# A change to a kernel

A Trainium2 kernel in raw Bass. Each change is traced through the code before it is run; then its result is given, and at the end why.

## The inputs

The reference program's inputs, by name, type and shape:

~~~text
L0_attn_x: float32 [4, 512, 256]
L0_attn_W_xproj: float32 [96, 256]
L0_attn_W_dt: float32 [256, 64]
L0_attn_b_dt: float32 [256]
L0_attn_A_log: float32 [256, 16]
L0_attn_D_param: float32 [256]
L0_ffn_gate_w: float32 [16, 256]
L0_ffn_expert_gate_up: float32 [16, 352, 256]
L0_ffn_expert_down: float32 [16, 256, 176]
L0_ffn_shared_gate_up: float32 [1408, 256]
L0_ffn_shared_down: float32 [256, 704]
L0_ffn_shared_gate_vec: float32 [1, 256]
L1_attn_in_proj_w: float32 [1344, 256]
L1_attn_conv_w: float32 [768, 4]
L1_attn_conv_b: float32 [768]
L1_attn_dt_bias: float32 [64]
L1_attn_A_log: float32 [64]
L1_attn_D: float32 [64]
L1_attn_norm_w: float32 [512]
L1_attn_out_proj_w: float32 [256, 512]
L1_ffn_gate_w: float32 [16, 256]
L1_ffn_w1: bfloat16 [16, 176, 256]
L1_ffn_w2: bfloat16 [16, 256, 176]
L1_ffn_w3: bfloat16 [16, 176, 256]
L1_ffn_sw1: bfloat16 [352, 256]
L1_ffn_sw2: bfloat16 [256, 352]
L1_ffn_sw3: bfloat16 [352, 256]
~~~

## The kernel

This version passes the check below. Parts that the changes do not touch are left out, as marked.

~~~python
from contextlib import ExitStack
import numpy as np
import concourse.bass as bass
from concourse import mybir
F32 = mybir.dt.float32
BF16 = mybir.dt.bfloat16
F16 = mybir.dt.float16
I32 = mybir.dt.int32
U32 = mybir.dt.uint32
ALU = mybir.AluOpType
ACT = mybir.ActivationFunctionType
X = mybir.AxisListType.X
P = 128
NB, L, D = 4, 512, 256
T = NB * L
TT = T // P
KD = D // P
E = 16
FI = 176
# ... lines 20 to 28 left out
NT0, NT1 = tiles_of(K0), tiles_of(K1)
MAXT = NT0 + AHEAD
# ... lines 31 to 34 left out
class Tally:
    def __init__(self, sem):
        self.sem, self.n, self.base = sem, 0, 0
    def done(self, ins):
        ins.then_inc(self.sem, 1)
        self.n += 1
        return self.now
    @property
    def now(self):
        return self.base + self.n
    def enter(self, i, per):
        self.start, self.per = self.n, per
        self.base, self.n = self.start + i * per, 0
    def leave(self, count):
        assert self.n == self.per, (self.n, self.per)
        self.base, self.n = 0, self.start + count * self.per
def build(nc, a, out):
    with ExitStack() as ctx:
        _program(nc, a, out, ctx)
def _program(nc, a, out, ctx):
    def sem(name):
# ... lines 56 to 61 stand in the diff
    before = sb("before", [P, P])
    iota = sb("iota", [P, P])
    iota128 = sb("iota128", [P, E])
    token_id = sb("token_id", [P, TT])
    not_first = sb("not_first", [P, E, TT])
    x0 = sb("x0", [P, TT, D])
    xnT = sb("xnT", [P, KD, T])
    stats = sb("stats", [P, TT, 6])
    ln = sb("ln", [P, 6, TT])
    token_i = sb("token_i", [P, MAXT], I32)
    to_i = sb("to_i", [P, MAXT], I32)
    slot_w = sb("slot_w", [P, 5])
    past_end = sb("past_end", [P, 1])
    expert_i = sb("expert_i", [P, MAXT], I32)
    xg = sb("xg", [P, 5, D + E])
    xgT = sb("xgT", [P, 2, KD, P])
    act_t = sb("act_t", [P, 2, FI])
# ... lines 79 to 84 stand in the diff
    gu1_f = nc.dram_tensor("gu1_f", (E, D, 2 * FI), F32).ap()
    down1_f = nc.dram_tensor("down1_f", (E, FI, D), F32).ap()
    w_cast, cleared = sem("w_cast"), sem("cleared")
    consts_ready = sem("consts_ready")
    x_loaded = sem("x_loaded")
    out_stored = sem("out_stored")
    vec, sca, poo = Tally(sem("vec")), Tally(sem("sca")), Tally(sem("poo"))
    waits_apart = sem("waits_apart")
    def apart(eng):
        eng.sem_inc(waits_apart, 1)
    once = {n: sem(n) for n in ("rms_in", "rms_out", "score_in", "score_out", "mask_ready", "onehots", "tokens")}
    class Layer:
        def __init__(self, l):
            self.rms_in, self.rms_out, self.xn_rows = once["rms_in"], once["rms_out"], sem(f"xn_rows{l}")
# ... lines 99 to 111 left out
            self.hT_ready, self.y_full, self.y_ready = sem(f"hT_ready{l}"), sem(f"y_full{l}"), sem(f"y_ready{l}")
# ... lines 113 to 118 left out
    ly = [Layer(0), Layer(1)]
    def shared_done(l):
        return NB * 4 + SH_BANKS[l]
    def layernorm_vector(v, l, xn):
        s = ly[l]
# ... lines 124 to 146 left out
        for t in range(TT):
            nc.vector.tensor_scalar(xn[:, t, :], x0[:, t, :], mean[:, t:t + 1], r[:, t:t + 1],
                                    ALU.subtract, ALU.mult).then_inc(s.xn_rows, 1)
    def layernorm_scalar(act, l):
        s = ly[l]
# ... lines 152 to 159 left out
    def layernorm_tensor(pe, l, xn):
        s = ly[l]
        if l == 0:
            pe.wait_ge(consts_ready, 1)
        for g in range(KD * TT // 4):
            k, q = g % KD, g // KD
            pe.wait_ge(s.xn_rows, 4 * q + 4)
# ... lines 167 to 171 left out
    def layernorm_sync(sp, l, xn):
        s = ly[l]
        sp.wait_ge(s.xn_rows, TT)
        sp.dma_start(xn_d[l].rearrange("(t p) d -> p t d", p=P)[:, :, 0:D], xn[:, :, :]).then_inc(s.xn_stored, 16)
    def clear_sums(sp):
        sp.wait_ge(consts_ready, 1)
        for to in (sum1_d, sum0_d[1]):
            sp.dma_start(to.rearrange("(t p) d -> p t d", p=P), yo[:, 0:1, :].to_broadcast([P, TT + 1, D])).then_inc(cleared, 16)
        sp.dma_start(sum0_d[0][T:, :], yo[:, 0, :]).then_inc(cleared, 16)
    def combine_store(sp, l, m):
        sp.wait_ge(ly[l].combined, 1)
        sp.wait_ge(ly[l].xn_stored, 16)
        sp.dma_start(xn_d[l].rearrange("(t p) d -> p t d", p=P)[:, :, D:], m["combine"]).then_inc(ly[l].xn_stored, 16)
    def route_tensor(pe, l, K, wr, nr, m):
        s = ly[l]
        NT = (NT0, NT1)[l] + AHEAD
# ... lines 188 to 206 left out
    def route_logits_tensor(pe, l, wr):
        s = ly[l]
# ... lines 209 to 216 left out
    def route_by_token_tensor(pe, l, m):
        s = ly[l]
# ... lines 219 to 222 left out
    def route_ranks_tensor(pe, l, m):
        s = ly[l]
# ... lines 225 to 228 left out
    def route_tokens_tensor(pe, l, K, m):
        s = ly[l]
        NT = (NT0, NT1)[l] + AHEAD
# ... lines 232 to 236 left out
    def route_scalar(act, l, m):
        s = ly[l]
        act.wait_ge(s.score_in, l + 1)
        nc.scalar.activation(m["score"], m["score"], ACT.Exp, scale=(1.0, -1.0)[l]).then_inc(s.score_out, 1)
    def route_rows_of_logits_vector(v, l, m):
        s = ly[l]
        v.wait_ge(s.logits, 1)
        nc.vector.tensor_copy(m["wide"], bank[:, 6, :]).then_inc(s.logits, 1)
    def route_scores_vector(v, l, nr, m):
        s = ly[l]
# ... lines 247 to 251 left out
        if l == 0:
            vec.done(nc.vector.tensor_reduce(m["mx"], logits[:, :, 0:E], X, ALU.max))
            v.wait_ge(vec.sem, vec.now)
            nc.vector.tensor_tensor(score, logits[:, :, 0:E], m["mx"].unsqueeze(2).to_broadcast([P, TT, E]),
# ... lines 256 to 258 left out
    def route_top_vector(v, l, m):
        s = ly[l]
# ... lines 261 to 278 left out
    def route_mask_vector(v, l, K, m):
        s = ly[l]
        score, chosen = m["score"], m["chosen"]
        v.wait_ge(vec.sem, vec.now)
        vec.done(nc.vector.tensor_tensor(score, score, m["mx"].unsqueeze(2).to_broadcast([P, TT, E]), ALU.mult))
        flat = chosen.rearrange("p t k e -> p (t k) e")
        vec.done(nc.vector.tensor_tensor(flat, m["idx"].rearrange("p t k -> p (t k)").unsqueeze(2).to_broadcast([P, TT * K, E]),
                                         iota[:, None, 0:E].to_broadcast([P, TT * K, E]), ALU.is_equal))
# ... lines 287 to 291 left out
    def route_count_vector(v, l, m):
        s = ly[l]
# ... lines 294 to 300 left out
        vec.done(nc.vector.tensor_tensor(m["cmp"], incl[:, :, TT - 1:TT].to_broadcast([P, E, E]),
                                         iota128[:, None, :].to_broadcast([P, E, E]), ALU.is_gt))
# ... lines 303 to 309 left out
    def route_tiles_vector(v, l, m):
        NT = (NT0, NT1)[l] + AHEAD
        pos = m["pos"]
        v.wait_ge(vec.sem, vec.now)
        vec.done(nc.vector.tensor_tensor(m["q_cmp"], m["tile_end"].unsqueeze(1).to_broadcast([P, NT, E]),
                                         iota[:, 0:NT, None].to_broadcast([P, NT, E]), ALU.is_le))
        vec.done(nc.vector.scalar_tensor_tensor(pos, m["ntile"].unsqueeze(2).to_broadcast([P, E, TT]), float(P), pos,
# ... lines 317 to 319 left out
    def route_slots_vector(v, l, K, m):
        NT = (NT0, NT1)[l] + AHEAD
# ... lines 322 to 339 left out
    def route_rows_vector(v, l, K, m, n0, n1):
        v.wait_ge(vec.sem, vec.now)
        n = n1 - n0
        vec.done(nc.vector.tensor_tensor(m["row_1h"][:, n0:n1, :], m["row_f"][:, n0:n1].unsqueeze(2).to_broadcast([P, n, P]),
                                         iota[:, None, :].to_broadcast([P, n, P]), ALU.is_equal))
    def route_tile_rows_vector(v, l, K, m, n0, n1):
        NT = (NT0, NT1)[l] + AHEAD
        v.wait_ge(vec.sem, vec.now)
        n = n1 - n0
        vec.done(nc.vector.tensor_tensor(m["tile_1h"][:, n0:n1, :], m["tile_f"][:, n0:n1].unsqueeze(2).to_broadcast([P, n, NT]),
                                         iota[:, None, 0:NT].to_broadcast([P, n, NT]), ALU.is_equal))
    def route_token_rows_vector(v, l, K, m, t0, t1):
        s = ly[l]
        NT = (NT0, NT1)[l] + AHEAD
        v.wait_ge(vec.sem, vec.now)
        by_token = m["tile_1h"].rearrange("p (t k) q -> p t (k q)", k=K)[:, t0:t1, :]
        last = nc.vector.tensor_tensor(by_token, by_token, token_id[:, t0:t1, None].to_broadcast([P, t1 - t0, K * NT]), ALU.mult)
        if t1 == TT:
            vec.done(last)
            v.wait_ge(vec.sem, vec.now)
            v.sem_inc(s.onehots, 1)
        else:
            vec.done(last)
    def route_index_vector(v, l, m):
        s = ly[l]
        NT = (NT0, NT1)[l] + AHEAD
# ... lines 366 to 370 left out
    def route_vector(v, l, K, nr, m):
        s = ly[l]
        NT = (NT0, NT1)[l] + AHEAD
# ... lines 374 to 377 left out
        if l == 0:
            vec.done(nc.vector.tensor_reduce(m["mx"], logits[:, :, 0:E], X, ALU.max))
            v.wait_ge(vec.sem, vec.now)
            nc.vector.tensor_tensor(score, logits[:, :, 0:E], m["mx"].unsqueeze(2).to_broadcast([P, TT, E]),
# ... lines 382 to 400 left out
        vec.done(nc.vector.tensor_tensor(score, score, m["mx"].unsqueeze(2).to_broadcast([P, TT, E]), ALU.mult))
        chosen = m["chosen"]
        flat = chosen.rearrange("p t k e -> p (t k) e")
        vec.done(nc.vector.tensor_tensor(flat, idx.rearrange("p t k -> p (t k)").unsqueeze(2).to_broadcast([P, TT * K, E]),
                                         iota[:, None, 0:E].to_broadcast([P, TT * K, E]), ALU.is_equal))
# ... lines 406 to 417 left out
        vec.done(nc.vector.tensor_tensor(m["cmp"], incl[:, :, TT - 1:TT].to_broadcast([P, E, E]),
                                         iota128[:, None, :].to_broadcast([P, E, E]), ALU.is_gt))
# ... lines 420 to 426 left out
        vec.done(nc.vector.tensor_tensor(m["q_cmp"], m["tile_end"].unsqueeze(1).to_broadcast([P, NT, E]),
                                         iota[:, 0:NT, None].to_broadcast([P, NT, E]), ALU.is_le))
        v.wait_ge(vec.sem, vec.now)
        vec.done(nc.vector.tensor_reduce(m["q_sum"], m["q_cmp"], X, ALU.add))
        vec.done(nc.vector.scalar_tensor_tensor(pos, m["ntile"].unsqueeze(2).to_broadcast([P, E, TT]), float(P), pos,
# ... lines 432 to 452 left out
        vec.done(nc.vector.tensor_tensor(m["row_1h"], m["row_f"].unsqueeze(2).to_broadcast([P, n, P]),
                                         iota[:, None, :].to_broadcast([P, n, P]), ALU.is_equal))
        vec.done(nc.vector.tensor_tensor(m["tile_1h"], m["tile_f"].unsqueeze(2).to_broadcast([P, n, NT]),
                                         iota[:, None, 0:NT].to_broadcast([P, n, NT]), ALU.is_equal))
        v.wait_ge(vec.sem, vec.now)
        by_token = m["tile_1h"].rearrange("p (t k) q -> p t (k q)", k=K)
        nc.vector.tensor_tensor(by_token, by_token,
                                token_id[:, :, None].to_broadcast([P, TT, K * NT]), ALU.mult).then_inc(s.onehots, 1)
# ... lines 461 to 465 left out
    def route_memory(scr, l, K, nr):
        NT = (NT0, NT1)[l] + AHEAD
# ... lines 468 to 498 left out
    def shared_tensor(pe, l, F, sg, su, sd, shT):
        s = ly[l]
# ... lines 501 to 520 left out
    def shared_scalar(act, l, F, th, beside=None):
        s = ly[l]
# ... lines 523 to 534 left out
    def shared_vector(v, l, F, th, shT, scale, beside=None):
        s = ly[l]
# ... lines 537 to 561 left out
    def shared_up_tensor(pe, l, F, sg, su, n):
        s = ly[l]
# ... lines 564 to 571 left out
    def shared_down_tensor(pe, l, F, sd, shT, c, j):
        s = ly[l]
# ... lines 574 to 581 left out
    def shared_tanh(act, l, th, n):
        s = ly[l]
# ... lines 584 to 586 left out
    def shared_silu(v, l, th, shT, n):
        s = ly[l]
# ... lines 589 to 594 left out
    def shared_add(v, l, scale, c, j):
        s = ly[l]
# ... lines 597 to 604 left out
    UN = N0 * 4
    with ExitStack() as c0:
# ... lines 607 to 637 left out
        after = M0 + m0["words"]
        assert TT * D <= M0 and after + TT * E <= (KD * 2 * FI + 2 * D) * E
# ... lines 640 to 642 left out
        s = ly[0]
# ... lines 644 to 650 left out
        hc_ready, y_added = sem("hc_ready"), [sem(f"y_added{bp}") for bp in range(2)]
# ... lines 652 to 672 left out
        def side_scalar(act, n):
# ... lines 674 to 676 left out
            elif n >= 2 * NB:
                c, hf = divmod(n - 2 * NB, 2)
                at = slice(c * 512, (c + 1) * 512)
# ... lines 680 to 683 left out
        def side_vector(v, n):
            if NB <= n < 2 * NB:
                at = slice((n - NB) * 512, (n - NB + 1) * 512)
# ... lines 687 to 698 left out
            elif n >= 2 * NB:
                c, hf = divmod(n - 2 * NB, 2)
                at = slice(c * 512, (c + 1) * 512)
# ... lines 702 to 738 left out
        def phase0_scalar(act):
# ... lines 740 to 755 left out
            for bp in range(2):
                for hf in range(2):
                    at = slice(bp * LB, (bp + 1) * LB)
                    nc.scalar.activation(dx[:, hf, at], dx[:, hf, at], ACT.Ln, bias=1.0).then_inc(z_log, 1)
        def phase0_vector(v):
# ... lines 761 to 804 left out
            for j in range(4):
                bp, hf = divmod(j, 2)
                at = slice(bp * LB, (bp + 1) * LB)
# ... lines 808 to 814 left out
        TICKS0 = UN * UNIT
        assert TICKS0 >= TILE * (NT0 + 2)
# ... lines 817 to 819 left out
        def unit_views(u):
            n, bp, hf = u // 4, u // 2 % 2, u % 2
            return n, hf, slice(bp * LB, (bp + 1) * LB)
# ... lines 823 to 826 left out
        def rows_product(pe, row, first, pair, full):
            bp = pair % 2
            for f in range(2):
                at = slice(bp * LB + f * 512, bp * LB + f * 512 + 512)
                last = nc.tensor.matmul(bank[:, first + f, :], pick[:, row:row + 1].to_broadcast([96, P]), parts[:, at],
# ... lines 832 to 837 left out
        def c_product(pe, pair):
            if pair:
                pe.wait_ge(hc_ready, 2 * pair)
# ... lines 841 to 854 left out
        def hid_transposes(pe, q):
            pe.wait_ge(s.hid_ready, q + 1)
            if q:
                pe.wait_ge(s.y_ready, q)
# ... lines 859 to 867 left out
        def layer0_tensor(pe):
# ... lines 869 to 872 left out
            for t in range(TICKS0):
                q, part = divmod(t, TILE)
                pair = (t + 1) // (2 * UNIT)
                if t % (2 * UNIT) == 2 * UNIT - 1 and pair < UN // 2:
                    b_product(pe, pair)
                if part == 1 and q < NT0:
                    hid_transposes(pe, q)
                if part == 1 and q + 2 < NT0:
# ... lines 881 to 883 left out
                if part == 0 and q + 1 < NT0:
                    gate_up(pe, q + 1)
                if part == 2 and q < NT0:
# ... lines 887 to 899 left out
        def gate_tanh(act, q):
            act.wait_ge(s.gu_full, q + 1)
            nc.scalar.activation(act_t[:, q % 2, :], bank[:, GB + q % 2, 0:FI], ACT.Tanh, scale=0.5).then_inc(s.tanh_ready, 1)
# ... lines 903 to 905 left out
        def y_copy(act, q):
            act.wait_ge(s.y_full, q + 1)
            if q > 4:
                act.wait_ge(s.added[(q - 5) % 2], 16 * ((q - 5) // 2 + 1))
            nc.scalar.activation(yo[:, q % 5, :], bank[:, HY, 0:D], ACT.Copy, scale=slot_w[:, q % 5:q % 5 + 1]).then_inc(s.y_ready, 1)
        def layer0_scalar(act):
            act.wait_ge(neg_a, 2)
            act.wait_ge(cleared, 48)
            act.wait_ge(delta_ready, 1)
            decay(act, 0)
            act.wait_ge(s.sh_out, NB * 4)
            for hf in range(2):
                nc.scalar.activation(y[:, :, hf, :], xnT[:, hf, :].rearrange("p (b t) -> p b t", t=LB), ACT.Copy, scale=d_par[:, hf:hf + 1]).then_inc(y_init, 1)
# ... lines 919 to 924 stand in the diff
                q, part = divmod(t, TILE)
                if part == 0 and q + 1 < NT0:
                    gate_tanh(act, q + 1)
                if part == 1 and q < NT0:
                    hT_copy(act, q)
                if part == 1 and q + 2 < NT0:
                    xT_copy(act, q + 2)
                if part == 2 and q < NT0:
                    y_copy(act, q)
                if t % UNIT == 0 and t // UNIT + 1 < UN:
                    decay(act, t // UNIT + 1)
        def silu(v, q):
            v.wait_ge(s.tanh_ready, q + 1)
            first = vec.done(nc.vector.scalar_tensor_tensor(act_t[:, q % 2, :], act_t[:, q % 2, :], 1.0, bank[:, GB + q % 2, 0:FI], ALU.add, ALU.mult))
            v.wait_ge(vec.sem, first)
            nc.vector.scalar_tensor_tensor(hid[:, q % 2, :], act_t[:, q % 2, :], 0.5, bank[:, GB + q % 2, FI:2 * FI],
# ... lines 941 to 943 left out
        def layer0_vector(v):
            for t in range(TICKS0):
# ... lines 946 to 948 left out
                if part == 2 and q + 1 < NT0:
# ... lines 950 to 966 left out
                if t % UNIT == 2:
                    v.wait_ge(c_full, pair + 1)
                    v.wait_ge(da_free, u + 1)
                    nc.vector.tensor_tensor(h, h, both(CROW), ALU.mult).then_inc(hc_ready, 1)
        def add_scan(pool, pair):
            pool.wait_ge(hc_ready, 2 * pair + 2)
# ... lines 973 to 976 left out
        def scatter_add(pool, q):
            pool.wait_ge(s.y_ready, q + 1)
# ... lines 979 to 987 left out
        def layer0_pool(pool):
# ... lines 989 to 995 left out
            for t in range(TICKS0 + 1):
# ... lines 997 to 999 left out
                if part == 0 and q + 6 < NT0:
                    gather(pool, q + 6)
                if part == 2 and 1 <= q <= NT0:
# ... lines 1003 to 1006 left out
        def sums0_load(sp):
            for k in range(2):
                sp.wait_ge(s.added[k], 16 * (NT0 // 2))
            for b in range(NB):
                rows = slice(4 * b, 4 * b + 4)
                for to, src in zip((odd_sum, x0), sum0_d[::-1]):
                    sp.dma_start(to[:, rows, :], src[b * L:(b + 1) * L, :].rearrange("(t p) d -> p t d", p=P)).then_inc(x_back[b], 16)
        def scan_out_tensor(pe):
            pe.wait_ge(s.y_ready, NT0)
            for t in range(TT):
                if t % 8 == 0:
                    pe.wait_ge(y_added[t // 8], 16 * (UN // 4))
# ... lines 1019 to 1022 left out
                nc.tensor.matmul(bank[:, XB + t % 4, 0:D], ident[:, :], odd_sum[:, t, :], start=True, stop=False)
                for hf in range(2):
                    last = nc.tensor.matmul(bank[:, XB + t % 4, hf * P:(hf + 1) * P], y[:, t // 8, hf, t % 8 * P:(t % 8 + 1) * P], ident[:, :],
                                            start=False, stop=(hf == 1))
                last.then_inc(yT_full, 1)
        def scan_out_vector(v):
            for t in range(TT):
                v.wait_ge(yT_full, t + 1)
                if t % 4 == 0:
                    v.wait_ge(x_back[t // 4], 32)
                nc.vector.tensor_tensor(x0[:, t, :], bank[:, XB + t % 4, 0:D], x0[:, t, :], ALU.add).then_inc(yT_free, 1)
                if t:
                    v.wait_ge(yT_free, t)
# ... lines 1036 to 1042 stand in the diff
    HP = HEADS // 2
    CH = L // Q
    PAIRS = CH // 2
    WF, WR = KD * 2 * FI + 2 * D, 3
    with ExitStack() as c1a, ExitStack() as c1:
        q1 = ly[1]
        w_in = sb("w_in", [P, KD, DI + C1], F32, c1)
        w_dt1 = sb("w_dt1", [P, KD, 2, HP], F32, c1)
        w_out = sb("w_out", [P, G1, D], F32, c1)
        norm_w = sb("norm_w", [P, G1], F32, c1)
        d_head = sb("d_head", [P, G1], F32, c1)
        conv_w = sb("conv_w", [P, C1 // P, 4], F32, c1)
        conv_b = sb("conv_b", [P, C1 // P], F32, c1)
        dt_b = sb("dt_b", [P, 2], F32, c1)
        a1 = sb("a1", [P, 2], F32, c1)
        SEG = Q + 24 + 6
        seg_l = sb("seg_l", [SEG, 2, G1, P], BF16, c1)
        xpad = sb("xpad", [P, 2, 3 + L], F32, c1)
        crow = sb("crow", [SEG, 2, HP, Q], BF16, c1)
        xq = sb("xq", [P, 2, HP // 2, 3, 2, HD], F32, c1)
        xd = sb("xd", [P, 2, HP, HD], F32, c1)
        w_dt_raw = xd[:, :, :, :].rearrange("p a n d -> p (a n d)")[:, 0:KD * 6 * HP].rearrange("p (k n) -> p k n", k=KD)
# ... lines 1065 to 1074 left out
        hg = areaD[:, 2048:4096].rearrange("p (g t) -> p g t", g=G1)
# ... lines 1076 to 1079 left out
        assert TT * D + m1["words"] + TT * E <= 11776
# ... lines 1081 to 1088 left out
        restart = sb("restart", [P, L], F32, c1a)
# ... lines 1090 to 1092 left out
        xb = sb("xb", [P, 2, G1, L], F32, c1)
        xB = sb("xB", [P, 2, CH, 2, Q], F32, c1)
        xC = sb("xC", [P, 2, L], F32, c1)
        gz_odd = sb("gz_odd", [P, G1, L], F32, c1)
        gz = (areaD[:, 4096:6144].rearrange("p (g t) -> p g t", g=G1), gz_odd)
        sq = sb("sq", [P, G1, P], F32, c1)
        sq_sum = sb("sq_sum", [P, P], F32, c1)
        ob = sb("ob", [P, PAIRS, D + 2], F32, c1)
        dw = sb("dw", [P, 2, CH, NB, HP], F32, c1)
        ecn = sb("ecn", [P, PAIRS, NB, HP, 2], F32, c1)
        dec = sb("dec", [P, 2, CH, HEADS], F32, c1)
        S = sb("S", [P, 2, DI], F32, c1)
        gb = sb("gb", [P, 2, Q + P], F32, c1)
        ys = sb("ys", [P, DI], F32, c1)
        rows1 = [z.rearrange("p (t d) -> p t d", d=D) for z in (xb[:, 0, 0:2, :].rearrange("p g t -> p (g t)"), xb[:, 0, 2:4, :].rearrange("p g t -> p (g t)"),
                                                                areaD[:, 4096:5120], areaD[:, 5120:6144])]
        rs = sb("rs", [P, 4, PAIRS], F32, c1)
        def hk(z):
            return z.rearrange("p h (k t) -> p h k t", t=Q)
        cp_d = nc.dram_tensor("cp_d", (3, CH, NB * HP, 2 * Q), BF16).ap()
        dec_d = nc.dram_tensor("dec_d", (NB, CH, HP, 2), F32).ap()
# ... lines 1114 to 1119 stand in the diff
        heads_stored, dw_taken = sem("heads_stored"), sem("dw_taken")
        conv_sum, conv_tanh, conv_out, gate_done = (sem(n) for n in ("conv_sum", "conv_tanh", "conv_out", "gate_done"))
        xt_full, xt_used, st_full, s_ready, yo_full, m_ready, m_used = (
            sem(n) for n in ("xt_full", "xt_used", "st_full", "s_ready", "yo_full", "m_ready", "m_used"))
        y_tok, yt_full, y_read, hg_ready, sq_ready, ssq_in, ssq_out, x_done = (
            sem(n) for n in ("y_tok", "yt_full", "y_read", "hg_ready", "sq_ready", "ssq_in", "ssq_out", "x_done"))
        sq_summed = sem("sq_summed")
        crow_in = [sem(f"crow_in{k}") for k in range(2)]
        dec_in = [sem(f"dec_in{k}") for k in range(2)]
        ring_full = [sem(f"ring_full{k}") for k in range(2)]
        ring_free = [sem(f"ring_free{k}") for k in range(2)]
        w_in_slot = [sem(f"w_in_slot{k}") for k in range(WR)]
        rows_in = [sem(f"rows_in{b}") for b in range(NB)]
        ST, XT, CS, YB, EB = 2, 5, 3, 4, 6
        SH = HP * HD
        st_sum = bank[:, ST:CS + 1, 0:SH].rearrange("p h (n d) -> p h n d", d=HD)
        CONV_ORDER = (4, 5, 0, 1, 2, 3)
        NPROJ = len(CONV_ORDER) + G1
# ... lines 1138 to 1140 left out
        for n in range(CHUNKS + 1):
# ... lines 1142 to 1144 left out
            for g in range(G1):
                if n < CHUNKS:
                    PIECES.append((b, "seg", step, g))
                if b + 1 < NB and (step * G1 + g) % 3 == 1 and (step * G1 + g) // 3 < NPROJ:
                    PIECES.append((b + 1, "proj", (step * G1 + g) // 3))
# ... lines 1150 to 1167 left out
        def group(b, step, g):
            return (b * CH + step) * G1 + g
        def proj_at(n, g, late):
            b, step = divmod(n, CH)
            m, left = divmod(step * G1 + g - 1 - late, 3)
# ... lines 1173 to 1175 left out
        def parts_at(n, g):
            return parts_of(NPROJ + n * G1 + g)
# ... lines 1178 to 1181 left out
        def expert_tensor(pe, n):
            q, part = divmod(n, 3)
            if part == 0 and q < NT1:
                eb = EB + q % 2
                pe.wait_ge(q1.gathered[q % 4], 16 * (q // 4 + 1))
                if q >= 2:
                    pe.wait_ge(q1.y_ready, q - 1)
# ... lines 1189 to 1210 left out
        def expert_scalar(act, n):
# ... lines 1212 to 1222 left out
            if part == 2 and q < NT1:
                act.wait_ge(q1.gu_full, q + 1)
                nc.scalar.activation(act_t[:, q % 2, :], bank[:, EB + q % 2, 0:FI], ACT.Tanh, scale=0.5).then_inc(q1.tanh_ready, 1)
            if part == 2 and 1 <= q <= NT1:
# ... lines 1227 to 1229 left out
                nc.scalar.activation(yo[:, (q - 1) % 4, :], bank[:, EB + (q - 1) % 2, 0:D], ACT.Copy,
                                     scale=slot_w[:, (q - 1) % 4:(q - 1) % 4 + 1]).then_inc(q1.y_ready, 1)
        def expert_vector(v, n):
            q, part = divmod(n, 3)
            if part == 0 and 1 <= q <= NT1:
                par, eb = (q - 1) % 2, EB + (q - 1) % 2
                v.wait_ge(q1.tanh_ready, q)
                vec.done(nc.vector.scalar_tensor_tensor(act_t[:, par, :], act_t[:, par, :], 1.0, bank[:, eb, 0:FI], ALU.add, ALU.mult))
                v.wait_ge(vec.sem, vec.now)
                nc.vector.scalar_tensor_tensor(hid[:, par, :], act_t[:, par, :], 0.5, bank[:, eb, FI:2 * FI], ALU.mult, ALU.mult).then_inc(q1.hid_ready, 1)
# ... lines 1240 to 1250 left out
            pool.wait_ge(q1.xn_stored, 32)
            for q in range(NT1 + 3):
                if q < NT1:
                    if q >= 4:
                        pool.wait_ge(q1.xT_ready, q - 3)
                    nc.gpsimd.indirect_dma_start(xg[:, q % 4, :], None, xn_d[1],
                                                 bass.IndirectOffsetOnAxis(ap=token_i[:, q:q + 1], axis=0)).then_inc(q1.gathered[q % 4], 16)
                if q >= 3:
                    scatter_add1(pool, q - 3)
        def scatter_add1(pool, q):
            pool.wait_ge(q1.y_ready, q + 1)
            if q:
# ... lines 1263 to 1293 stand in the diff
                for u in range(2):
                    last = nc.gpsimd.tensor_copy(w_dt1[:, k, u, :].rearrange("p (g h j) -> p g h j", h=2, j=4), by_head[:, k, u, 0:4, :, :])
# ... lines 1296 to 1308 stand in the diff
                sp.dma_start(a1[b * HP:(b + 1) * HP, :], heads_d[1]).then_inc(w_heads, 16)
            for to, src in ((w_in[:, :, :], a["w_in1"].rearrange("(k p) n -> p k n", p=P)),
                            (w_out[:, :, :], a["w_out1"].rearrange("(g p) d -> p g d", p=P)),
                            (norm_w[:, :], a["norm_w"]), (d_head[:, :], a["d_head"]),
                            (conv_w[:, :, :].rearrange("p j i -> p (j i)"), a["conv_w"]), (conv_b[:, :], a["conv_b"])):
                sp.dma_start(to, src).then_inc(w_ssd, 16)
        UPS1 = NB * F1
        RANKS1_UP, TOKENS1_UP = 4, 10
        def downs1_at(n):
            return (n - F1 - 1) // F1 if n > F1 and (n - 1) % F1 == 0 else None
        def dt_tensor(pe, hf):
            pe.wait_ge(w_dt_ready, 2 * KD)
            if hf:
                pe.wait_ge(dt_act, hf)
            for k in range(KD):
                for b in range(NB):
                    last = nc.tensor.matmul(bank[b * HP:(b + 1) * HP, 7, :], w_dt1[:, k, hf, :], xnT[:, k, b * L:(b + 1) * L],
# ... lines 1326 to 1357 left out
        def dt_sum_vector(v):
            v.wait_ge(a_ready, 2)
            v.wait_ge(consts1, 1)
# ... lines 1361 to 1364 left out
            for hf in range(2):
                vec.done(nc.vector.tensor_tensor_scan(cT[:, hf, :], restart[:, :], rest1[:, hf, :], 0.0, ALU.mult, ALU.add))
            v.wait_ge(vec.sem, vec.now)
            for hf in range(2):
                by_chunk = hk(cT)[:, hf]
                last = nc.vector.tensor_tensor(l1[:, hf, :, :], by_chunk[:, :, Q - 1:Q].to_broadcast([P, CH, Q]), by_chunk, ALU.subtract)
# ... lines 1371 to 1483 left out
        def heads_out_sync(sp):
# ... lines 1485 to 1488 left out
            for b in range(NB):
                for hf in range(2):
                    sp.dma_start(dec_d[b].rearrange("k n h -> n k h")[:, :, hf], e1[b * HP:(b + 1) * HP, hf, Q - 1::Q],
# ... lines 1492 to 1494 left out
        def scan1_sync(sp):
            def heads_of(b):
                if b > 1:
                    state_of(sp, b - 1, 0)
                sp.dma_start(dec[:, b % 2, :, :].rearrange("p k h -> p (k h)"),
                             dec_d[b:b + 1].rearrange("b k n h -> b (k n h)").to_broadcast([P, CH * HEADS])).then_inc(dec_in[b % 2], 16)
            def crow_of(n):
                b, kk = divmod(n, CH)
                if n > 1:
                    sp.wait_ge(m_ready, group(b, kk, 0) - G1 + 1)
                for r in range(3):
                    of_b = cp_d[r, kk, b * HP:(b + 1) * HP, :]
                    sp.dma_start(seg_l[Q + 8 * r:Q + 8 * r + 8, kk % 2, :, :], of_b.rearrange("(g j) x -> j g x", j=8)).then_inc(crow_in[kk % 2], 16)
# ... lines 1508 to 1514 stand in the diff
            for t in range(NPROJ):
                for m in parts_of(t):
                    expert_sync(sp, m)
            crow_of(1)
            for n in range(CHUNKS + 1):
                b, step = divmod(n, CH)
                for g in range(G1):
                    if g == 0 and 0 < n < CHUNKS - 1:
                        crow_of(n + 1)
                    for m in parts_at(n, g):
                        expert_sync(sp, m)
                if step == 2 and b + 1 < NB:
# ... lines 1527 to 1536 left out
        def scan1_tensor(pe):
            pe.wait_ge(consts1, 2)
# ... lines 1539 to 1541 left out
            def output(b, t):
                o, full = make(pe, b, "out", t)
                pe.wait_ge(sq_summed, b * PAIRS + t + 1)
                for g in range(G1):
                    nc.tensor.matmul(o[:, 0:D], hg[:, g, t * P:(t + 1) * P], w_out[:, g, :], start=(g == 0), stop=(g == G1 - 1))
                nc.tensor.matmul(o[:, D:D + 2], sq_sum[:, :], ones[:, 0:2], start=True, stop=True).then_inc(full, 1)
            def segment(b, step, g):
# ... lines 1549 to 1552 left out
                nc.tensor.matmul(o[:, :], seg_l[:, step % 2, g, :], crow[:, step % 2, 8 * g:8 * g + 8, :].rearrange("p j t -> p (j t)"),
# ... lines 1554 to 1564 left out
            for n in range(CHUNKS + 1):
# ... lines 1566 to 1568 left out
                at = slice(step * Q, (step + 1) * Q)
                if n < CHUNKS:
# ... lines 1571 to 1578 left out
                    for g in range(G1):
                        for hf in range(2):
                            last = nc.tensor.matmul(bank[hf * Q:hf * Q + Q, XT, g * Q:(g + 1) * Q], xb[:, par, g, at],
                                                    ident[:, :].rearrange("p (n h d) -> p n h d", h=2, d=HD)[:, :, hf, :], start=True, stop=True)
                    last.then_inc(xt_full, 1)
                for g in range(G1):
# ... lines 1585 to 1598 left out
                    if g == 0 and n < CHUNKS and step:
# ... lines 1600 to 1605 left out
                        for hf, to in enumerate((ST, CS)):
                            r = slice(hf * Q, (hf + 1) * Q)
# ... lines 1608 to 1615 left out
                if n % 2 == 0 and n:
                    pair = (n - 2) // 2
                    pe.wait_ge(y_tok, pair + 1)
                    half = slice(0, P) if pair % PAIRS else slice(Q, P)
                    for g in range(G1):
                        last = nc.tensor.matmul(bank[:, YB, g * P + half.start:(g + 1) * P], ys[half, g * P:(g + 1) * P], ident[half, half],
                                                start=False, stop=(g == G1 - 1))
# ... lines 1623 to 1633 left out
        def scan1_scalar(act):
            act.wait_ge(consts1, 2)
# ... lines 1636 to 1654 left out
            def projected(b, m):
# ... lines 1656 to 1662 left out
                else:
# ... lines 1664 to 1666 left out
                    else:
                        act.wait_ge(gate_done, b * G1 + g - 1)
# ... lines 1669 to 1680 left out
            for n in range(CHUNKS + 1):
# ... lines 1682 to 1689 left out
                for g in range(G1):
# ... lines 1691 to 1710 left out
        def weights1_vector(v):
# ... lines 1712 to 1714 left out
            for g in range(G1):
                vec.done(nc.vector.tensor_scalar(w_out[:, g, :], w_out[:, g, :], norm_w[:, g:g + 1], None, ALU.mult))
            v.wait_ge(vec.sem, vec.now)
            v.sem_inc(dt_dve, 1)
        def scan1_vector(v):
            v.wait_ge(consts1, 2)
# ... lines 1721 to 1725 left out
            def silu_of(b, n):
                v.wait_ge(conv_tanh, b * 6 + n + 1)
                j = CONV_ORDER[n]
                if j == G1:
# ... lines 1730 to 1732 left out
                else:
                    to = xb[:, b % 2, j, :] if j < G1 else xC[:, b % 2, :]
                    last = nc.vector.scalar_tensor_tensor(to, tb[:, n % 2, :], 1.0, cv[:, n % 2, :], ALU.add, ALU.mult)
                last.then_inc(conv_out, 1)
            def products(b, step, g):
                taken(v, b, "seg", step, g)
                if b * CH + step:
                    v.wait_ge(m_used, group(b, step, g) - G1 + 1)
                nc.vector.tensor_tensor(mm[:, g, :].rearrange("p (j t) -> p j t", t=Q), ex[:, g % 2, :].rearrange("p (j t) -> p j t", t=Q),
                                        gb[:, step % 2, 0:Q].unsqueeze(1).to_broadcast([P, 8, Q]), ALU.mult).then_inc(m_ready, 1)
            def gated(b, t):
                at = slice(t * P, (t + 1) * P)
                v.wait_ge(yt_full, b * PAIRS + t + 1)
                for g in range(G1):
# ... lines 1747 to 1749 left out
            def gate(b, t):
                at = slice(t * P, (t + 1) * P)
# ... lines 1752 to 1799 left out
            for n in range(CHUNKS + 1):
                b, step = divmod(n, CH)
                ob_, old = divmod(n - 1, CH)
                if n % 2 == 0 and n:
                    t = (n - 2) // 2 % PAIRS
                    half = slice(0, P) if t else slice(Q, P)
                    v.wait_ge(yo_full, ob_ * PAIRS + t + 1)
                    nc.vector.tensor_tensor(ys[half, :].rearrange("p (h d) -> p h d", d=HD), bank[half, CS, :].rearrange("p (h d) -> p h d", d=HD),
                                            ecn[half, t, ob_, :, :].rearrange("p n h -> p (n h)").unsqueeze(2).to_broadcast([half.stop - half.start, HEADS, HD]),
# ... lines 1809 to 1814 left out
                if n < CHUNKS:
                    v.wait_ge(xt_full, n + 1)
                    for z in range(2):
                        for hf in range(2):
                            r = slice(hf * Q, (hf + 1) * Q)
                            x_half = bank[r, XT, 0:HP * HD].rearrange("p (a u d) -> p a u d", u=2, d=HD)
                            to = (xq[r, step % 2, :, 0:3:2, hf, :], xd[r, step % 2, :, :].rearrange("p (a u) d -> p a u d", u=2))[z]
                            last = nc.vector.tensor_tensor(to, x_half, dw[r, z, step, b, :].rearrange("p (a u) -> p a u", u=2).unsqueeze(3)
                                                           .to_broadcast([Q, HP // 2, 2, HD]), ALU.mult)
                    last.then_inc(xt_used, 1)
                    taken(v, b, "gb", step)
                for g in range(G1):
# ... lines 1827 to 1844 left out
                    if g == 1 and n < CHUNKS and step > 1:
# ... lines 1846 to 1849 left out
                        s_new, s_old = (S[:, k % 2, :].rearrange("p (h d) -> p h d", d=HD) for k in (step, old))
                        decayed = vec.done(nc.vector.tensor_tensor(s_new, s_old, dec[:, b % 2, old, :].unsqueeze(2).to_broadcast([P, HEADS, HD]), ALU.mult))
                    if g == 2 and n < CHUNKS and step:
                        v.wait_ge(st_full, b * (CH - 1) + old + 1)
                        s_sum = S[:, step % 2, :].rearrange("p (n h d) -> p h n d", h=2, d=HD)
# ... lines 1855 to 1872 left out
        def constants(pool):
            def credit(semaphore, n):
                pool.sem_inc(semaphore, n)
            for q in ly:
                credit(q.sh_free, 2)
            for l in range(2):
                credit(ly[l].sh_pfree, SH_BANKS[l])
            poo.done(nc.gpsimd.memset(ident[:, :], 0.0))
            poo.done(nc.gpsimd.memset(ones[:, :], 1.0))
            poo.done(nc.gpsimd.memset(not_first[:, :, :], 1.0))
            poo.done(nc.gpsimd.memset(yo[:, 0, :], 0.0))
            poo.done(nc.gpsimd.memset(pick[:, :], 0.0))
            pool.wait_ge(poo.sem, poo.now)
            poo.done(nc.gpsimd.affine_select(out=ident[:, :], in_=ident[:, :], compare_op=ALU.not_equal, fill=1.0,
                                             base=0, pattern=[[-1, P]], channel_multiplier=1))
            poo.done(nc.gpsimd.affine_select(out=before[:, :], in_=ones[:, :], compare_op=ALU.is_gt, fill=0.0,
                                             base=0, pattern=[[1, P]], channel_multiplier=-1))
            poo.done(nc.gpsimd.memset(not_first[:, :, 0:1], 0.0))
            for part in range(3):
                poo.done(nc.gpsimd.affine_select(out=pick[:, 0:2 * N0], in_=pick[:, 0:2 * N0], compare_op=ALU.not_equal, fill=1.0,
                                                 base=-part * 2 * N0, pattern=[[-1, 2 * N0]], channel_multiplier=1))
                pool.wait_ge(poo.sem, poo.now)
            poo.done(nc.gpsimd.iota(iota[:, :], [[1, P]], base=0, channel_multiplier=0, allow_small_or_imprecise_dtypes=True))
            poo.done(nc.gpsimd.iota(iota128[:, :], [[P, E]], base=0, channel_multiplier=0, allow_small_or_imprecise_dtypes=True))
            poo.done(nc.gpsimd.iota(past_end[:, :], [[0, 1]], base=T + 1, channel_multiplier=1, allow_small_or_imprecise_dtypes=True))
            poo.done(nc.gpsimd.iota(token_id[:, :], [[P, TT]], base=1, channel_multiplier=1, allow_small_or_imprecise_dtypes=True))
            pool.wait_ge(poo.sem, poo.now)
            pool.sem_inc(consts_ready, 1)
# ... lines 1901 to 1909 left out
        def load0_sync(sp):
            sp.dma_start(x0[:, :, :], a["x"].rearrange("(t p) d -> p t d", p=P)).then_inc(x_loaded, 16)
            wx = a["w_xproj"].rearrange("(k p) e -> p k e", p=P)
            for r in range(3):
                sp.dma_start(wbc[:, :, r, :], wx[:, :, R0:]).then_inc(w_scan, 16)
            sp.dma_start(wdr[:, :, :], wx[:, :, 0:R0]).then_inc(w_scan, 16)
            sp.dma_start(wdt[:, :], a["w_dt"]).then_inc(w_scan, 16)
            sp.dma_start(b_dt[:, :], a["b_dt"]).then_inc(w_scan, 16)
            sp.dma_start(a_neg[:, :, 0:N0], a["a_log0"].rearrange("(h p) n -> p h n", p=P)).then_inc(w_scan, 16)
            sp.dma_start(d_par[:, :], a["d_par"]).then_inc(s.w_router, 16)
            sp.dma_start(wr0[:, :, 0:E + 1], a["gate0"].rearrange("(k p) e -> p k e", p=P)).then_inc(s.w_router, 16)
            sp.dma_start(sg0[:, :, 0:SI0], a["sgate0"].rearrange("(k p) f -> p k f", p=P)).then_inc(s.w_shared, 16)
            sp.dma_start(su0[:, :, 0:SI0], a["sup0"].rearrange("(k p) f -> p k f", p=P)).then_inc(s.w_shared, 16)
            full = SI0 // P
            sp.dma_start(sd0[:, 0:full, :], a["sdown0"][0:full * P, :].rearrange("(f p) d -> p f d", p=P)).then_inc(s.w_shared, 16)
# ... lines 1925 to 1930 stand in the diff
            combine_store(sp, 0, m0)
            sp.wait_ge(s.indices, 1)
            sp.wait_ge(s.xn_stored, 32)
            sp.wait_ge(s.score2_in, 1)
            load_gate_up(sp, 1)
            load_down(sp)
        def pads0_vector(v):
            vec.done(nc.vector.memset(wr0[:, :, E + 1:], 0.0))
            vec.done(nc.vector.memset(sg0[:, :, SI0:], 0.0))
            vec.done(nc.vector.memset(su0[:, :, SI0:], 0.0))
            rest = SI0 % P
# ... lines 1942 to 1957 stand in the diff
            vec.done(nc.vector.memset(sg1[:, :, SI1:], 0.0))
            vec.done(nc.vector.memset(su1[:, :, SI1:], 0.0))
            rest = SI1 % P
            nc.vector.memset(sd1[rest:P, F1 - 1, :], 0.0).then_inc(q1.pads, 1)
        block = ctx.enter_context(nc.Block())
        @block.sync
        def _(sp):
            load0_sync(sp)
# ... lines 1966 to 1971 stand in the diff
            sp.wait_ge(w_cast, 32)
            heads_out_sync(sp)
            scan1_sync(sp)
# ... lines 1975 to 1980 stand in the diff
            experts1_pool(pool)
        @block.scalar
        def _(act):
            layernorm_scalar(act, 0)
            phase0_scalar(act)
            layer0_scalar(act)
            layernorm_scalar(act, 1)
            phase1_scalar(act)
            dw_scalar(act)
            scan1_scalar(act)
        @block.tensor
        def _(pe):
# ... lines 1993 to 2013 left out
def kernel(**inputs):
# ... lines 2015 to 2022 left out
    DI, HEADS = 512, 64
# ... lines 2024 to 2027 left out
    arrays = dict(
# ... lines 2029 to 2037 left out
        w_in1=last_first(proj[:-HEADS]),
        w_dt1=last_first(np.repeat(by_half(proj[-HEADS:])[:, None], 3, axis=1).reshape(6 * 32, D)),
        w_out1=last_first(g["L1_attn_out_proj_w"]), norm_w=columns(g["L1_attn_norm_w"]),
        d_head=columns(np.repeat(g["L1_attn_D"], DI // HEADS)),
# ... lines 2042 to 2047 left out
    aps = {n: nc.dram_tensor(f"in_{n}", v.shape, mybir.dt.from_np(v.dtype), kind="ExternalInput").ap() for n, v in arrays.items()}
    out = nc.dram_tensor("out", (T, D), F32, kind="ExternalOutput").ap()
# ... lines 2050 to 2052 left out
~~~

## The check

Each version is built for the chip and then run in the instruction-level simulator with its race detector on. The run must end, and the outputs must be finite and agree with the reference within bounds. A version can fail by a data race, a semaphore race, a deadlock, NaN or inf, wrong values, a read of memory that it has not written, or a refusal by the build. The simulator fills memory that was never written with NaN and refuses most reads of bytes that still belong to an earlier tile.

## Change 1, to the kernel above

~~~diff
--- before.py
+++ after.py
@@ -56,6 +56,7 @@
         return ctx.enter_context(nc.semaphore(name))
     def sb(name, shape, dt=F32, at=ctx):
         return at.enter_context(nc.sbuf_tensor(name, shape, dt))
+    Q = 64
     bank = ctx.enter_context(nc.psum_tensor("bank", [P, 8, 512], F32))
     ident = sb("ident", [P, P])
     ones = sb("ones", [P, P])
@@ -79,6 +80,9 @@
     hid = sb("hid", [P, 2, FI])
     hidT = sb("hidT", [FH, 2, 2, P])
     yo = sb("yo", [P, 5, D])
+    pat = act_t[0:Q + 30, :, :].rearrange("p a f -> p (a f)").bitcast(BF16)[:, 0:P + 8 * Q]
+    seg_pat, crow_pat = pat[:, 0:P], pat[0:Q + 24, P:]
+    pat_d = nc.dram_tensor("pat_d", (Q + 30, P + 8 * Q), BF16).ap()
     xn_d = [nc.dram_tensor(f"xn_d{l}", (T, D + E), F32).ap() for l in range(2)]
     sum0_d = [nc.dram_tensor(f"sum0_{k}", (T + P, D), F32).ap() for k in range(2)]
     sum1_d = nc.dram_tensor("sum1", (T + P, D), F32).ap()
@@ -919,6 +923,7 @@
                 if hf == 0:
                     xT_copy(act, 0)
             act.wait_ge(delta_ready, 4)
+            act.wait_ge(pattern_stored, 16)
             gate_tanh(act, 0)
             xT_copy(act, 1)
             for t in range(TICKS0):
@@ -1036,7 +1041,8 @@
                     vec.done(nc.vector.bn_stats(stats[:, t - 1, :], x0[:, t - 1, :]))
             v.wait_ge(yT_free, TT)
             vec.done(nc.vector.bn_stats(stats[:, TT - 1, :], x0[:, TT - 1, :]))
-    HEADS, HD, NS, C1, Q = 64, 8, 128, 768, 64
+    HEADS, HD, NS, C1 = 64, 8, 128, 768
+    assert Q == 64
     DI = HEADS * HD
     NEVER = -1e38
     G1 = DI // P
@@ -1114,6 +1120,7 @@
         heads_d = [nc.dram_tensor(n, (HP, 2), F32).ap() for n in ("dt_b_d", "a_log_d")]
         heads_in, w_dt_ready, w_ssd, a_ready, consts1 = (sem(n) for n in ("heads_in", "w_dt_ready", "w_ssd", "a_ready", "consts1"))
         w_heads = sem("w_heads")
+        patterns, pattern_stored, pattern_rows = sem("patterns"), sem("pattern_stored"), sem("pattern_rows")
         dt_pe, dt_act, dt_dve = sem("dt_pe"), sem("dt_act"), sem("dt_dve")
         DT_TAKEN, DT_LOG, DT_E, DT_EXP = 2, 3, 4, 5
         DT_SUM, CP_READY, DT_W, W_READY = 1, 2, 3, 4
@@ -1263,31 +1270,46 @@
                 pool.wait_ge(q1.added[0], 16 * q)
             nc.gpsimd.indirect_dma_start(sum1_d, bass.IndirectOffsetOnAxis(ap=to_i[:, q:q + 1], axis=0),
                                          yo[:, q % 4, :], None, compute_op=ALU.add).then_inc(q1.added[0], 16)
+        def patterns_pool(pool):
+            by_head = seg_pat[:, :].rearrange("p (h t) -> p h t", t=Q)
+            by_group = crow_pat[:, :].rearrange("p (j t) -> p j t", t=Q)
+            rows = slice(Q, Q + 24)
+            poo.done(nc.gpsimd.memset(pat, 0.0))
+            pool.wait_ge(poo.sem, poo.now)
+            poo.done(nc.gpsimd.affine_select(out=by_group[0:Q], in_=by_group[0:Q], compare_op=ALU.is_ge, fill=NEVER,
+                                             base=0, pattern=[[0, 8], [1, Q]], channel_multiplier=-1))
+            poo.done(nc.gpsimd.affine_select(out=by_head[0:Q], in_=by_head[0:Q], compare_op=ALU.not_equal, fill=1.0,
+                                             base=0, pattern=[[0, 2], [-1, Q]], channel_multiplier=1))
+            for part in range(3):
+                poo.done(nc.gpsimd.affine_select(out=by_group[rows], in_=by_group[rows], compare_op=ALU.not_equal, fill=-1.0,
+                                                 base=-part * 8, pattern=[[-1, 8], [0, Q]], channel_multiplier=1))
+                poo.done(nc.gpsimd.affine_select(out=by_head[Q:], in_=by_head[Q:], compare_op=ALU.not_equal, fill=1.0,
+                                                 base=-(24 + 2 * part), pattern=[[-1, 2], [0, Q]], channel_multiplier=1))
+                pool.wait_ge(poo.sem, poo.now)
+            pool.sem_inc(patterns, 1)
+        def patterns_store(sp):
+            sp.wait_ge(patterns, 1)
+            sp.dma_start(pat_d, pat).then_inc(pattern_stored, 16)
+        def crow_pattern_sync(sp):
+            sp.wait_ge(pattern_stored, 16)
+            sp.wait_ge(ly[0].y_ready, NT0)
+            sp.dma_start(crow[0:Q + 24, :, :, :].rearrange("p s (g j) t -> p (s g) (j t)", j=8),
+                         pat_d[0:Q + 24, P:].unsqueeze(1).to_broadcast([Q + 24, 2 * G1, 8 * Q])).then_inc(pattern_rows, 16)
+        def seg_pattern_sync(sp):
+            sp.wait_ge(q1.xn_rows, TT)
+            sp.dma_start(seg_l[:, :, :, :].rearrange("p s g x -> p (s g) x"),
+                         pat_d[:, 0:P].unsqueeze(1).to_broadcast([SEG, 2 * G1, P])).then_inc(pattern_rows, 16)
         def scan1_constants(pool):
-            sel = seg_l[:, :, :, :].rearrange("p s g (h t) -> p (s g) h t", t=Q)
-            rows = slice(Q, SEG)
-            poo.done(nc.gpsimd.memset(seg_l[:, :, :, :], 0.0))
-            poo.done(nc.gpsimd.memset(crow[0:Q + 24, :, :, :], 0.0))
+            pool.wait_ge(ly[0].y_ready, NT0)
             poo.done(nc.gpsimd.memset(xpad[:, :, 0:3], 0.0))
             poo.done(nc.gpsimd.memset(xq[:, :, :, :, :, :], 0.0))
-            pool.wait_ge(poo.sem, poo.now)
-            poo.done(nc.gpsimd.affine_select(out=crow[0:Q, :, :, :], in_=crow[0:Q, :, :, :], compare_op=ALU.is_ge, fill=NEVER,
-                                             base=0, pattern=[[0, 2 * HP], [1, Q]], channel_multiplier=-1))
-            poo.done(nc.gpsimd.affine_select(out=sel[0:Q], in_=sel[0:Q], compare_op=ALU.not_equal, fill=1.0,
-                                             base=0, pattern=[[0, 4 * G1], [-1, Q]], channel_multiplier=1))
-            by_group = crow[Q:Q + 24, :, :, :].rearrange("p s (g j) t -> p (s g) j t", j=8)
-            for part in range(3):
-                poo.done(nc.gpsimd.affine_select(out=by_group, in_=by_group, compare_op=ALU.not_equal, fill=-1.0,
-                                                 base=-part * 8, pattern=[[0, 2 * G1], [-1, 8], [0, Q]], channel_multiplier=1))
-                poo.done(nc.gpsimd.affine_select(out=sel[rows], in_=sel[rows], compare_op=ALU.not_equal, fill=1.0,
-                                                 base=-(24 + 2 * part), pattern=[[0, 2 * G1], [-1, 2], [0, Q]], channel_multiplier=1))
-                pool.wait_ge(poo.sem, poo.now)
-            pool.sem_inc(consts1, 1)
-            pool.sem_inc(consts1, 1)
-        def dt_weights_pool(pool):
+            pool.wait_ge(q1.xn_rows, 1)
             poo.done(nc.gpsimd.memset(restart[:, :], 1.0))
             pool.wait_ge(poo.sem, poo.now)
-            nc.gpsimd.memset(restart[:, :].rearrange("p (k t) -> p k t", t=Q)[:, :, 0:1], 0.0).then_inc(consts1, 1)
+            poo.done(nc.gpsimd.memset(restart[:, :].rearrange("p (k t) -> p k t", t=Q)[:, :, 0:1], 0.0))
+            pool.wait_ge(poo.sem, poo.now)
+            pool.sem_inc(consts1, 2)
+        def dt_weights_pool(pool):
             pool.wait_ge(heads_in, 16 * 5)
             by_head = w_dt_raw.rearrange("p k (h q j u) -> p k u q h j", h=2, j=4, u=2)
             for k in range(KD):
@@ -1296,13 +1318,14 @@
                     last.then_inc(w_dt_ready, 1)
         W_SSD = 16 * 6
         def head_weights(sp):
-            sp.wait_ge(q1.xn_rows, 1)
+            sp.wait_ge(ly[0].y_ready, NT0)
             sp.dma_start(w_dt_raw, a["w_dt1"].rearrange("(k p) n -> p k n", p=P)).then_inc(heads_in, 16)
             for to, src in zip(heads_d, (a["dt_b1"], a["a_log1"])):
                 for h in range(2):
                     sp.dma_start(to.rearrange("(q h j) u -> q h j u", h=2, j=4)[:, h, :, :],
                                  src[0:HP, :].rearrange("(q j u) h -> q j u h", j=4, u=2)[:, :, :, h], allow_slow_non_contiguous=True).then_inc(heads_in, 16)
         def scan1_weights(sp):
+            seg_pattern_sync(sp)
             sp.wait_ge(heads_in, 16 * 5)
             for b in range(NB):
                 sp.dma_start(dt_b[b * HP:(b + 1) * HP, :], heads_d[0]).then_inc(w_heads, 16)
@@ -1508,7 +1531,7 @@
                     sp.dma_start(crow[Q + 24 + 2 * r:Q + 26 + 2 * r, kk % 2, :, :],
                                  of_b.rearrange("n (h t) -> h n t", h=2)).then_inc(crow_in[kk % 2], 16)
             heads_of(0)
-            sp.wait_ge(consts1, 2)
+            sp.wait_ge(pattern_rows, 16 * 2)
             crow_of(0)
             for m in range(-5, 0):
                 expert_sync(sp, m)
@@ -1925,6 +1948,7 @@
             sp.dma_start(sd0[0:SI0 - full * P, full, :], a["sdown0"][full * P:, :]).then_inc(s.w_shared, 16)
             layernorm_sync(sp, 0, xn_tok)
             clear_sums(sp)
+            patterns_store(sp)
             sp.wait_ge(s.xn_stored, 16)
             sp.wait_ge(s.tr_full, KD * TT // 4)
             load_gate_up(sp, 0)
@@ -1942,16 +1966,16 @@
             last = nc.vector.memset(sd0[rest:P, F0 - 1, :], 0.0)
             last.then_inc(s.pads, 1)
         def load1_pool(pool):
-            pool.wait_ge(q1.xn_rows, 1)
+            pool.wait_ge(hc_ready, UN)
             pool.dma_start(wr1[:, :, 0:E], a["gate1"].rearrange("(k p) e -> p k e", p=P)).then_inc(q1.w_router, 16)
             pool.dma_start(sg1[:, :, 0:SI1], a["sgate1"].rearrange("(k p) f -> p k f", p=P)).then_inc(q1.w_shared, 16)
             pool.dma_start(su1[:, :, 0:SI1], a["sup1"].rearrange("(k p) f -> p k f", p=P)).then_inc(q1.w_shared, 16)
             full = SI1 // P
             pool.dma_start(sd1[:, 0:full, :], a["sdown1"][0:full * P, :].rearrange("(f p) d -> p f d", p=P)).then_inc(q1.w_shared, 16)
             pool.dma_start(sd1[0:SI1 - full * P, full, :], a["sdown1"][full * P:, :]).then_inc(q1.w_shared, 16)
+            scan1_constants(pool)
             dt_weights_pool(pool)
             pool.wait_ge(w_dt_ready, 2 * KD)
-            scan1_constants(pool)
             pool.wait_ge(q1.indices, 1)
         def pads1_vector(v):
             vec.done(nc.vector.memset(wr1[:, :, E:], 0.0))
@@ -1966,6 +1990,7 @@
             sums0_store(sp)
             sums0_load(sp)
             head_weights(sp)
+            crow_pattern_sync(sp)
             layernorm_sync(sp, 1, xn_tok1)
             scan1_weights(sp)
             combine_store(sp, 1, m1)
@@ -1975,6 +2000,7 @@
         @block.gpsimd
         def _(pool):
             constants(pool)
+            patterns_pool(pool)
             cast_weights(pool)
             layer0_pool(pool)
             load1_pool(pool)
~~~

### Trace

1. The diff, hunk by hunk.
 - `Q = 64` moves to the top; a later `assert Q == 64` replaces the tuple entry.
 - `pat` is a bf16 view of `act_t[0:94]`, with views `seg_pat` and `crow_pat`; `pat_d` is a DRAM tensor (94, 640) bf16.
 - `layer0_scalar` gains `act.wait_ge(pattern_stored, 16)` before `gate_tanh(act, 0)`.
 - Semaphores `patterns`, `pattern_stored` and `pattern_rows` are created.
 - `patterns_pool` builds `pat`; `patterns_store` writes `pat_d`; `crow_pattern_sync` and `seg_pattern_sync` broadcast it into `crow` and `seg_l`.
 - `scan1_constants` keeps `xpad` and `xq`, takes over `restart` from `dt_weights_pool`, has new waits, and moves ahead of `dt_weights_pool`.
 - `head_weights` waits on `ly[0].y_ready` instead of `q1.xn_rows`; `load1_pool` waits on `hc_ready` at UN.
 - `scan1_sync` waits for `pattern_rows` at 32.

2. Sizes of `pat`. `act_t` is [P, 2, 176] fp32: 352 words, 704 bf16. The slice takes 0:128+512 = 640 columns, so it fits. Rows are 0:94. `seg_pat` is [94,128]; `crow_pat` is [88,512]. `SEG = Q + 24 + 6 = 94`, matching `pat_d`. One `act_t` row is contiguous, so `(a f)` merges and the bitcast is legal.

3. Contents. In the old code `crow[0:Q]` had NEVER where t - p < 0, over 2*HP blocks; the new pattern [[0,8],[1,Q]] with multiplier -1 does the same. `by_group[rows]` starts at partition 64: value = local p - 8*part - j, as before. The old `sel` used `rows = slice(Q, SEG)`; the new `by_head[Q:]` is 64:94, the same 30 rows, with base -(24 + 2 part) unchanged. The broadcast puts `crow` at (s g)=2*G1=8 repeats of 512 and `seg_l` at 8 repeats of 128. `crow` is [SEG,2,32,64]; "(g j)" with j=8 gives g=4, then "p (s g) (j t)" is [88,8,512]. Shapes agree.

4. Are the fills ordered? The memset of `pat` is followed by `pool.wait_ge(poo.sem, poo.now)`. The first two selects touch rows 0:64 of disjoint columns. In each part, `by_group[rows]` and `by_head[Q:]` are disjoint columns, and the wait closes each part. `patterns` rises after the last wait. The store therefore sees finished bytes.

5. Who else touches `act_t` early? `gate_tanh(act, 0)` writes `act_t[:, 0, :]`, and the Scalar queue has waited for `pattern_stored` at 16. Vector writes `act_t` in `silu` after `tanh_ready`, which follows. Is `act_t` borrowed elsewhere before then, in phase 0? The printed lines show none.

6. Does the new Scalar wait close a cycle? `patterns_store` follows `clear_sums`, which waits for `consts_ready`; `patterns` comes from Pool directly after `constants`. Scalar already waited `cleared` at 48. Before the store, Sync waits `xn_rows` inside `layernorm_sync`, which Vector gives early. No printed line makes these wait on Scalar's layer-0 loop.

7. `crow` and `seg_l` live in context c1, entered after `with ExitStack() as c0`. Is c0's space reused by c1? `sb(..., c1)` allocates after c0 is closed, so c1's buffers share addresses with layer-0 buffers such as `y`, `parts`, `odd_sum`, `h`, `da` and the layer-0 weights. The old code filled all of these after `q1.xn_rows`, which means after layer 0's scan output was consumed. The new code writes some earlier, so which layer-0 buffer lies underneath decides it.

8. Early writes. `crow` goes after `ly[0].y_ready >= NT0` plus Sync's `pattern_stored`. `xpad`, `xq` and `w_dt_raw` (in `xd`) go after `y_ready >= NT0`. wr1, sg1, su1 and sd1 go after `hc_ready >= UN`. What has finished at `y_ready = NT0`? The expert work of layer 0 on Tensor, Vector and Scalar: gate_up, hid, and the Scalar copies. Tensor's later reads, in `scan_out_tensor`, are of `y`, `odd_sum`, `ident`; `x0` is top-level. Sync order adds that `sums0_load` has issued before `head_weights`, after `s.added`.

9. Does the scan finish by `y_ready = NT0`? TICKS0 = UN*UNIT with `assert TICKS0 >= TILE * (NT0 + 2)`, so the last expert tile is at tick 3*NT0-1 or so, and at least two tiles of ticks remain. `y_ready` NT0 can therefore precede the last scan units, whose decays write `da` and whose products read `h`, `parts` and `pick`. For Pool, `hc_ready >= UN` comes first in `load1_pool`, and `layer0_pool` itself is finished in program order, so `xpad`, `xq` and the weights come after the last C multiply. `hc_ready` rises once per unit (`hc_ready, 1` at t % UNIT == 2), so UN is reached when the last multiply completes.

10. For Sync, does anything earlier order the end of the scan? `sums0_load` waits `s.added[k]` at 16*(NT0//2), which concerns the expert tiles alone. `sums0_store` is left out of the print in its body. So the write into `crow` and `w_dt_raw` is ordered after the expert tiles, and not by a printed line after the last unit of the scan. Does that matter? Only if the bytes under `crow` or `xd` belong to a buffer that the scan still uses. `crow` and `xd` come after `w_in` (KD*(DI+C1) = 2*1280 words = 10240 bytes), `w_dt1` (512 bytes), `w_out` (4*256 words = 4096 bytes), `seg_l` (2048 bytes), `xpad` (4120 bytes). `crow` is 2*32*64*2 = 8192 bytes near offset 21 KB of c1, `xq` 2*16*3*2*8*4 = 12288, `xd` 2*32*8*4 = 2048. The c0 declarations are in omitted lines 607 to 637, so what lies there cannot be read.

11. The diff is selective, which tells which waits were matched to what lies below: `crow` and `w_dt_raw` behind `y_ready`, `seg_l` behind `q1.xn_rows >= TT`, `restart` behind `q1.xn_rows >= 1`. `seg_l`, at offset about 15 KB, waits for the whole layernorm, consistent with its lying under `odd_sum` or `y`, read until `scan_out_tensor` ends. `crow` and `xd` would lie under expert or scan weights. Nothing printed contradicts this.

12. Readers of the new bytes. `crow_of(0)` writes after `pattern_rows` 32, both broadcasts complete; two DMAs share that semaphore, and 32 is the full sum. Tensor's reads of `seg_l` and `crow` come after `crow_in`, by way of Sync's wait. `w_dt_raw` is read by Pool after `heads_in` 80: one load plus 2*2 = 5 DMAs. `xd` is then overwritten by the scan only after `w_dt_ready`.

13. `consts1`: the old total was 3 (two plus one with `restart`); now 2, by one `sem_inc`. Waiters printed are `consts1, 1` in `dt_sum_vector` and `consts1, 2` in the scan bodies. `restart` is finished before the increment, so 1 is safe and 2 is reachable. Pool waits only on `y_ready` and `xn_rows` there, which Scalar and Vector give without `consts1`.

14. Semaphore count rises by three, to a total that is not formable here; the Trainium skill gives 256.

15. Weighing: the pattern values, the waits and the counts agree. The riskiest new access is the `crow` broadcast after `sp.wait_ge(ly[0].y_ready, NT0)`, over bytes a layer-0 buffer held; no printed line closes it beyond that wait and the scattered-add waits before it, and no conflict is shown. The forecast is a pass, with a data race as the main alternative.

Verdict before the run: it passes the check (chance of passing: 66 in 100).

### Result

The version passed the check. It also gave the right result on a Trainium2 chip.

## Why change 1 passed

A near version read memory that it had not written, or went out of bounds:

~~~text
RuntimeError: Attempt to read data for sbuf tensor act_t (id: 24) accessed memory that's partially uninitialized
~~~

From that version to this one:

~~~diff
--- before.py
+++ after.py
@@ -1275,6 +1275,5 @@
             by_group = crow_pat[:, :].rearrange("p (j t) -> p j t", t=Q)
             rows = slice(Q, Q + 24)
-            poo.done(nc.gpsimd.memset(seg_pat[:, :], 0.0))
-            poo.done(nc.gpsimd.memset(crow_pat[:, :], 0.0))
+            poo.done(nc.gpsimd.memset(pat, 0.0))
             pool.wait_ge(poo.sem, poo.now)
             poo.done(nc.gpsimd.affine_select(out=by_group[0:Q], in_=by_group[0:Q], compare_op=ALU.is_ge, fill=NEVER,
@@ -1305,4 +1304,5 @@
             poo.done(nc.gpsimd.memset(xpad[:, :, 0:3], 0.0))
             poo.done(nc.gpsimd.memset(xq[:, :, :, :, :, :], 0.0))
+            pool.wait_ge(q1.xn_rows, 1)
             poo.done(nc.gpsimd.memset(restart[:, :], 1.0))
             pool.wait_ge(poo.sem, poo.now)
~~~

It breaks most easily in the store `sp.dma_start(pat_d, pat)`, which reads all of `pat`: 94 rows by 640 bf16 columns of `act_t`. `seg_pat` covers rows 0:94, columns 0:128. `crow_pat` is `pat[0:Q + 24, P:]`, rows 0:88, columns 128:640. The two views together leave rows 88:94 of columns 128:640 uncovered, 6 × 512 elements.

The near version cleared `seg_pat` and `crow_pat` separately, and the selects write only inside those views. No printed line writes that corner before the store, hence "accessed memory that's partially uninitialized" on `act_t`. The message names the tensor but not the reader; the store is the only printed read of that corner before `gate_tanh` writes over it. `poo.done(nc.gpsimd.memset(pat, 0.0))` covers all 94 × 640, and the `poo.sem` wait and `patterns` put it before the store.

The deciding rule comes from the check: a DMA store that reads SBUF bytes never written is refused. The broadcasts read only `pat_d[0:Q + 24, P:]` and `pat_d[:, 0:P]`, so the corner reaches no result; no chip run of the near version is shown.

The other added line, `pool.wait_ge(q1.xn_rows, 1)`, holds back the `restart` memset and what follows it on Pool, and writes no byte of `act_t`, so it does not bear on this message. Early reuse of layer-0 space is guarded by `y_ready`, `hc_ready` and `xn_rows`; the layout beneath is left out, and the passing simulator run found no conflict.

The trace in hindsight. Step 4 comes nearest: "The memset of `pat`" precedes the selects and the store. Step 2 had both 94 and 88 rows, but no step joined them to ask whether the whole stored rectangle was written, so the near version's fault stayed unseen.

False: step 10, "`xq` 2*16*3*2*8*4 = 12288"; the product is 6144 bytes. Step 13, "Pool waits only on `y_ready` and `xn_rows` there"; it also waits twice on its own `poo.sem`, harmlessly.

Steps 7 to 11 rest on the left-out c0 layout; what lies under `seg_l`, `crow` and `xd` is a guess, and step 9 guesses the factor in "3*NT0-1". The pass settles that doubt for the simulated run and the build's semaphore total in step 14.

To carry over. When a staging buffer is cleared through several views and then stored whole, add up the views' rows and columns against the stored rectangle; a shorter view leaves a corner unwritten.
